# A change to a kernel

A Trainium2 kernel in raw Bass. Each change is traced through the code before it is run; then its result is given, and at the end why.

## The inputs

From the reference program:

~~~python
kernel_name = 'mk_dlrm_tower_d1_rec_r8_2e50d0'
~~~

The reference program's inputs, by name, type and shape:

~~~text
dense_ctx: float32 [2048, 16]
ids: int32 [2048, 27]
tbl_0: float32 [1250, 128]
tbl_1: float32 [12500, 128]
tbl_2: float32 [1000, 128]
tbl_3: float32 [1000, 128]
tbl_4: float32 [1250, 128]
tbl_5: float32 [1250, 128]
tbl_6: float32 [1000, 128]
tbl_7: float32 [1000, 128]
tbl_8: float32 [1000, 128]
tbl_9: float32 [125000, 128]
tbl_10: float32 [12500, 128]
tbl_11: float32 [12500, 128]
tbl_12: float32 [1000, 128]
tbl_13: float32 [12500, 128]
tbl_14: float32 [1250, 128]
tbl_15: float32 [12500, 128]
tbl_16: float32 [1000, 128]
tbl_17: float32 [1250, 128]
tbl_18: float32 [1250, 128]
tbl_19: float32 [1000, 128]
tbl_20: float32 [12500, 128]
tbl_21: float32 [1250, 128]
tbl_22: float32 [1000, 128]
tbl_23: float32 [12500, 128]
tbl_24: float32 [1000, 128]
tbl_25: float32 [12500, 128]
tbl_26: float32 [1000, 128]
W_top1: float32 [367, 512]
b_top1: float32 [512]
W_top2: float32 [512, 256]
b_top2: float32 [256]
W_top3: float32 [256, 1]
~~~

## The kernel

This version passes the check below.

~~~python
import concourse.bass as bass
from concourse import mybir
from contextlib import ExitStack
P = 128
BATCH, D = 2048, 128
FEATURES = 27
DENSE = 16
ONEHOT = [2, 3, 6, 7, 8, 12, 16, 19, 22, 24, 26]
GATHERED = [f for f in range(FEATURES) if f not in ONEHOT]
NG, NO = len(GATHERED), len(ONEHOT)
DMA_RING = 4096
BLK = 256
BLOCKS = BATCH // BLK
TILES = BLK // P
NT = BATCH // P
QUAD = 4
NQ = BLK // QUAD
PAD = P // QUAD
VOCAB = 1000
CHUNKS = 8
VP = VOCAB // CHUNKS
PART = 2
PARTS = CHUNKS // PART
MASK_RING = 5
FIRST_RING = MASK_RING + 4
FIRST_PARTS = NO * PARTS
IDB_RING = 3
GROUP = 4
NGR = NG // GROUP
SLOTS = GATHERED + ONEHOT
SLOT = FEATURES
RING = 5
PAIRS = (NO + 1) // 2
def lookup(b, f):
    return NO * b + f
def pair(b, v):
    return PAIRS * b + v
def mask_slot(n):
    return n % FIRST_RING if n < FIRST_PARTS else (n - FIRST_PARTS) % MASK_RING
def mask_before(n):
    return max((m + 1 for m in range(n) if mask_slot(m) == mask_slot(n)), default=0)
def group(t, g):
    return NGR * t + g
UNIT_Q = 8
UNITS = NQ // UNIT_Q
UNITS_TILE = UNITS // TILES
H1, H2 = 512, 256
M1, M2 = H1 // P, H2 // P
MLP_STEPS = M1 + M2 + 1
MLP_FREED = M2 + 1
STRIDE = FEATURES + 1
KMAX = 13
I_CHUNKS = [(0, 9), (9, 18), (18, 26)]
DENSE_HALF = DENSE // 2
DENSE_AT = 9 * KMAX
FAR_AT = 8 * KMAX
BIAS_AT = FAR_AT + 13
K_ROWS = [DENSE_AT + DENSE_HALF, DENSE_AT + DENSE_HALF, BIAS_AT + 1]
PARTS_UNTIL = [6, 12, 18, 24, 29, 34, 39, NO * PARTS]
SPLIT_Z_AT, LAYER1_AT, SPLIT_H1_AT, LAYER2_AT, LAYER3_AT = 3, (3, 4, 5, 6), (5, 7), 7, 0
LATE_LAYER2_AT, LATE_LAYER3_AT = 1, 2
LATE_LAYER1_AT = 5
LOAD_Z_AT = 1
GROUPS_AT = {0: 0, 1: 1, 2: 2, 3: 3}
FIRST_GROUPS_AT = {1: 0, 2: 1, 4: 2, 6: 3}
def unit_parts(u):
    return [(k // PARTS, k % PARTS) for k in range(PARTS_UNTIL[u - 1] if u > 0 else 0, PARTS_UNTIL[u])]
def build(nc, ids_gather, ids_onehot, dense, tables, w1, b1, w2, b2, w3, y):
    f32, f32r, i32 = mybir.dt.float32, mybir.dt.float32r, mybir.dt.int32
    ALU = mybir.AluOpType
    ACT = mybir.ActivationFunctionType
    dots_dram = nc.dram_tensor("dots_dram", (BLOCKS, P, FEATURES * NQ), f32).ap()
    with ExitStack() as ctx:
        def sb(name, shape, dt):
            return ctx.enter_context(nc.sbuf_tensor(name, shape, dt))
        def pb(name, shape):
            return ctx.enter_context(nc.psum_tensor(name, shape, f32))
        def sem(name):
            return ctx.enter_context(nc.semaphore(name))
        tab_hi = sb("tab_hi", [P, NO, CHUNKS, D], f32r)
        tab_lo = sb("tab_lo", [P, NO, CHUNKS, D], f32r)
        emb = sb("emb", [P, 2, BLK * SLOT], f32)
        rows = sb("rows", [P, RING, GROUP, D], f32)
        idx = sb("idx", [P, NG * NT], i32)
        idb = sb("idb", [P, IDB_RING, BLK], i32)
        mask = sb("mask", [P, MASK_RING, PART, BLK], f32r)
        dots = sb("dots", [P, 2, FEATURES * NQ], f32)
        zT = sb("zT", [P, 3, BLK], f32)
        z_hi = sb("z_hi", [P, 3, BLK], f32r)
        z_lo = sb("z_lo", [P, 3, BLK], f32r)
        w1_hi = sb("w1_hi", [P, 3, H1], f32r)
        w1_lo = sb("w1_lo", [P, 3, H1], f32r)
        w2_hi = sb("w2_hi", [P, M1, H2], f32r)
        w2_lo = sb("w2_lo", [P, M1, H2], f32r)
        w3_sb = sb("w3_sb", [P, M2], f32)
        b2_sb = sb("b2_sb", [P, M2], f32)
        h1_hi = sb("h1_hi", [P, M1, BLK], f32r)
        h1_lo = sb("h1_lo", [P, M1, BLK], f32r)
        h2 = sb("h2", [P, M2, BLK], f32)
        ident = sb("ident", [P, P], f32)
        cmp_i = sb("cmp_i", [P, CHUNKS], i32)
        cmp = sb("cmp", [P, CHUNKS], f32)
        STAGES = 6
        staged = [emb[0:VP, 1, k * CHUNKS * D:(k + 1) * CHUNKS * D] for k in range(STAGES)]
        first_idb = [dots[:, f // STAGES, f % STAGES * BLK:(f % STAGES + 1) * BLK].bitcast(i32) for f in range(NO)]
        masks_at = ([mask[:, k] for k in range(MASK_RING)]
                    + [x[:, 2 * k:2 * k + 2, :] for x in (h1_hi, h1_lo) for k in range(M1 // 2)])
        w1_staged = dots[:, 1, 0:3 * H1].rearrange("p (c n) -> p c n", c=3)
        w2_staged = [zT[:, c, :] for c in range(3)] + [h2[:, 0, :]]
        samples = [emb[:, k, :].rearrange("p (b s) -> p b s", s=SLOT) for k in range(2)]
        Y_ROWS, Y_COLS = PAD * (QUAD - 1) + 1, BLK // QUAD
        tile_ps = pb("tile_ps", [P, 2, 512])
        onehot_ps = pb("onehot_ps", [P, 2, 512])
        dots_ps = pb("dots_ps", [P, 2, 512])
        mlp_ps = pb("mlp_ps", [P, 2, 512])
        idx_in = sem("idx_in")
        table_in = [sem(f"table_in{f}") for f in range(NO)]
        first_idb_in = [sem(f"first_idb_in{f}") for f in range(NO)]
        idb_in = [sem(f"idb_in{k}") for k in range(IDB_RING)]
        w1_in = sem("w1_in")
        weights_in = sem("weights_in")
        gathered = [sem(f"gathered{k}") for k in range(RING)]
        ident_zeroed = sem("ident_zeroed")
        ident_ready = sem("ident_ready")
        cmp_iota = sem("cmp_iota")
        cmp_ready = sem("cmp_ready")
        hi_ready = sem("hi_ready")
        lo_ready = sem("lo_ready")
        dots_ps_zero = sem("dots_ps_zero")
        mask_ready = sem("mask_ready")
        mask_used = sem("mask_used")
        tile_ps_full = sem("tile_ps_full")
        tile_ps_empty = sem("tile_ps_empty")
        onehot_ps_empty = sem("onehot_ps_empty")
        dots_ps_full = sem("dots_ps_full")
        dots_ps_empty = sem("dots_ps_empty")
        mlp_ps_full = sem("mlp_ps_full")
        mlp_ps_empty = sem("mlp_ps_empty")
        dots_out = [sem(f"dots_out{k}") for k in range(2)]
        last_out = [sem(f"last_out{q}") for q in range(TILES)]
        z_in = [sem(f"z_in{c}") for c in range(3)]
        late_z_in = [sem(f"late_z_in{c}") for c in range(3)]
        late_dense_in = sem("late_dense_in")
        last_z_in = [sem(f"last_z_in{c}") for c in range(3)]
        dense_in = sem("dense_in")
        z_hi_ready = sem("z_hi_ready")
        z_split = sem("z_split")
        w1_hi_ready = sem("w1_hi_ready")
        w1_lo_ready = sem("w1_lo_ready")
        w2_hi_ready = sem("w2_hi_ready")
        w2_lo_ready = sem("w2_lo_ready")
        ones_ready = sem("ones_ready")
        h1_hi_ready = sem("h1_hi_ready")
        h1_split = sem("h1_split")
        relu2_half_done = sem("relu2_half_done")
        y_out = sem("y_out")
        block = ctx.enter_context(nc.Block())
        LAST = BLOCKS - 1
        LAST_HALF = FEATURES * NQ // TILES
        def dots_store(b, at, src, ng, s):
            dst = bass.AP(dots_dram.tensor, b * P * FEATURES * NQ + at + s * ng,
                          [[FEATURES * QUAD * ng, FEATURES], [QUAD * ng, FEATURES], [1, ng]])
            return dst, src[PAD * s:PAD * s + FEATURES, :].rearrange("p (j g) -> p j g", g=ng)
        def z_loads(b, at, cols, ng):
            row, first = QUAD * ng, b * P * FEATURES * NQ + at
            for c, (a, z) in enumerate(I_CHUNKS):
                yield c, zT[0:(z - a) * KMAX, c, cols], bass.AP(
                    dots_dram.tensor, first + (STRIDE * a + 1) * row,
                    [[row, KMAX], [STRIDE * row, z - a], [1, row]])
            yield 2, zT[FAR_AT:FAR_AT + 13, 2, cols], bass.AP(
                dots_dram.tensor, first + (KMAX + 1) * row, [[STRIDE * row, 13], [1, row]])
        def z_loads_tile(q):
            return z_loads(LAST, q * P * LAST_HALF, slice(q * P, (q + 1) * P), NQ // TILES)
        def dense_load(b):
            return (zT[DENSE_AT:DENSE_AT + DENSE_HALF, 0:2, :],
                    dense[:, b * BLK:(b + 1) * BLK].rearrange("(c p) x -> p c x", c=2))
        last_quarters = [ps[:, i, 0:BLK] for ps in (tile_ps, onehot_ps) for i in range(2)]
        def y_ps(b):
            return dots_ps if b == LAST - 1 else mlp_ps
        def hidden2(b):
            return h2 if b < LAST else zT
        def y_at(b):
            return h2[0:Y_ROWS, 0, 0:Y_COLS] if b < LAST else zT[0:Y_ROWS, 2, 0:Y_COLS]
        @block.sync
        def _(sp):
            def load_idb(b, f):
                n = lookup(b - 1, f)
                if n >= IDB_RING:
                    sp.wait_ge(mask_ready, FIRST_PARTS + PARTS * (n - IDB_RING + 1))
                sp.dma_start(idb[:, n % IDB_RING, :],
                             ids_onehot[f:f + 1, b * BLK:(b + 1) * BLK].broadcast_to([P, BLK])
                             ).then_inc(idb_in[n % IDB_RING], 16)
            def load_first_idb(f):
                sp.dma_start(first_idb[f], ids_onehot[f:f + 1, 0:BLK].broadcast_to([P, BLK])
                             ).then_inc(first_idb_in[f], 16)
            def load_table(f):
                if f >= STAGES:
                    sp.wait_ge(lo_ready, f - STAGES + 1)
                for a, z in ((0, 112), (112, VP)):
                    sp.dma_start(staged[f % STAGES][a:z, :],
                                 tables[ONEHOT[f]].rearrange("(p c) d -> p (c d)", c=CHUNKS)[a:z, :]
                                 ).then_inc(table_in[f], 16)
            def load_weights():
                sp.wait_ge(mask_ready, FIRST_PARTS)
                row = 0
                for c, rows_in in enumerate(K_ROWS[:2] + [BIAS_AT]):
                    sp.dma_start(w1_staged[0:rows_in, c, :], w1[row:row + rows_in, :]).then_inc(w1_in, 16)
                    row += rows_in
                sp.dma_start(w1_staged[BIAS_AT:BIAS_AT + 1, 2, :], b1).then_inc(w1_in, 16)
                for c in range(M1):
                    sp.dma_start(w2_staged[c], w2[c * P:(c + 1) * P, :]).then_inc(weights_in, 16)
                sp.dma_start(w3_sb[:, :], w3).then_inc(weights_in, 16)
                sp.dma_start(b2_sb[:, :], b2).then_inc(weights_in, 16)
            def load_dense(b):
                if b == 0:
                    sp.wait_ge(ones_ready, 1)
                else:
                    sp.wait_ge(z_split, 3 * b)
                sp.dma_start(*dense_load(b)).then_inc(dense_in, 16)
            def store_dots(b, at, src, ng, landed, samples_of_quad=range(QUAD)):
                for s in samples_of_quad:
                    sp.dma_start(*dots_store(b, at, src, ng, s)).then_inc(landed, 16)
            def store_y(b):
                sp.wait_ge(mlp_ps_empty, MLP_FREED * (b + 1) if b < LAST else MLP_FREED * (b + 1) - 1)
                sp.dma_start(y[0:1, b * BLK:(b + 1) * BLK].rearrange("o (q n) -> (o q) n", q=QUAD),
                             h2[0:Y_ROWS:PAD, 0, 0:Y_COLS] if b < LAST else zT[0:Y_ROWS:PAD, 2, 0:Y_COLS]
                             ).then_inc(y_out, 16)
            sp.dma_start(idx[:, :], ids_gather).then_inc(idx_in, 16)
            for f in range(NO):
                load_first_idb(f)
                load_table(f)
            for f in range(IDB_RING):
                load_idb(1, f)
            load_weights()
            for b in range(BLOCKS):
                if b > 0:
                    sp.wait_ge(dots_ps_empty, UNITS * b)
                    store_dots(b - 1, 0, dots[:, (b - 1) % 2, :], NQ, dots_out[(b - 1) % 2], range(QUAD // 2))
                if b < LAST:
                    load_idb(b + 1, IDB_RING)
                if b > 0:
                    store_dots(b - 1, 0, dots[:, (b - 1) % 2, :], NQ, dots_out[(b - 1) % 2],
                               range(QUAD // 2, QUAD))
                    load_dense(b - 1)
                if b < LAST:
                    load_idb(b + 1, IDB_RING + 1)
                if 2 <= b < LAST:
                    store_y(b - 2)
                if b < LAST:
                    for f in range(IDB_RING + 2, NO):
                        load_idb(b + 1, f)
                if b + 2 < BLOCKS:
                    for f in range(IDB_RING):
                        load_idb(b + 2, f)
            sp.wait_ge(dots_out[(LAST - 1) % 2], 16 * QUAD * ((LAST - 1) // 2 + 1))
            for c, dst, src in z_loads(LAST - 1, 0, slice(0, BLK), NQ):
                sp.dma_start(dst, src).then_inc(z_in[c], 16)
            for q in range(TILES):
                sp.wait_ge(dots_ps_empty, UNITS * LAST + UNITS_TILE * (q + 1))
                store_dots(LAST, q * P * LAST_HALF, dots[:, LAST % 2, q * LAST_HALF:(q + 1) * LAST_HALF],
                           NQ // TILES, last_out[q], range(QUAD) if q == 0 else range(QUAD // 2))
                if q == 0:
                    store_y(LAST - 2)
            sp.wait_ge(z_split, 3 * LAST)
            sp.wait_ge(last_out[TILES - 1], 16 * QUAD)
            for c, dst, src in z_loads_tile(TILES - 1):
                if c < 2:
                    sp.dma_start(dst, src).then_inc(last_z_in[c], 16)
            store_y(LAST - 1)
            sp.wait_ge(y_out, 16 * LAST)
            store_y(LAST)
            sp.wait_ge(y_out, 16 * BLOCKS)
        @block.gpsimd
        def _(pool):
            nc.gpsimd.iota(cmp_i[:, :], pattern=[[1, CHUNKS]], base=0, channel_multiplier=CHUNKS
                           ).then_inc(cmp_iota, 1)
            nc.gpsimd.memset(ident[:, :], 0.0).then_inc(ident_zeroed, 1)
            pool.wait_ge(ident_zeroed, 1)
            nc.gpsimd.affine_select(out=ident[:, :], in_=ident[:, :], compare_op=ALU.not_equal, fill=1.0,
                                    base=0, pattern=[[-1, P]], channel_multiplier=1).then_inc(ident_ready, 1)
            pool.wait_ge(ident_ready, 1)
            pool.wait_ge(idx_in, 16)
            for t in range(NT):
                for g in range(NGR):
                    n = group(t, g)
                    if n >= RING:
                        pool.wait_ge(tile_ps_full, n - RING + 1)
                    for i in range(GROUP):
                        feature, at = SLOTS[GROUP * g + i], GROUP * n + i
                        nc.gpsimd.indirect_dma_start(
                            rows[:, n % RING, i, :], None, tables[feature][:, :],
                            bass.IndirectOffsetOnAxis(idx[:, at:at + 1], 0)
                            ).then_inc(gathered[n % RING], 16)
            pool.wait_ge(z_split, 3 * LAST)
            nc.gpsimd.dma_start(*dense_load(LAST)).then_inc(late_dense_in, 16)
            pool.wait_ge(last_out[0], 16 * QUAD)
            for c, dst, src in z_loads_tile(0):
                nc.gpsimd.dma_start(dst, src).then_inc(late_z_in[c], 16)
            pool.wait_ge(last_out[TILES - 1], 16 * QUAD)
            for c, dst, src in z_loads_tile(TILES - 1):
                if c == 2:
                    nc.gpsimd.dma_start(dst, src).then_inc(last_z_in[c], 16)
        @block.scalar
        def _(act):
            def split_hi(f):
                act.wait_ge(table_in[f], 32)
                nc.scalar.copy(tab_hi[0:VP, f, :, :].rearrange("p c d -> p (c d)"), staged[f % STAGES]
                               ).then_inc(hi_ready, 1)
            def empty_onehot(b, v):
                a, z = 2 * v, min(2 * v + 2, NO)
                act.wait_ge(mask_used, PARTS * lookup(b, z))
                nc.scalar.copy(samples[b % 2][:, :, NG + a:NG + z],
                               onehot_ps[:, pair(b, v) % 2, 0:(z - a) * BLK].rearrange(
                                   "p (k b) -> p b k", k=z - a)
                               ).then_inc(onehot_ps_empty, 1)
            def empty_group(t, g):
                b, q, at = t // TILES, t % TILES, GROUP * g
                n = group(t, g)
                act.wait_ge(tile_ps_full, n + 1)
                nc.scalar.copy(samples[b % 2][:, q * P:(q + 1) * P, at:at + GROUP],
                               tile_ps[:, n % 2, :].rearrange("p (k b) -> p b k", k=GROUP)
                               ).then_inc(tile_ps_empty, 1)
            def empty_dots(b, u):
                act.wait_ge(dots_ps_full, UNITS * b + u + 1)
                if u == 0 and b == 1:
                    act.wait_ge(w1_lo_ready, 1)
                if u == 0 and b >= 2:
                    act.wait_ge(dots_out[b % 2], 16 * QUAD * (b // 2))
                if b < LAST:
                    dst = dots[:, b % 2, :].rearrange("p (j g) -> p j g", g=NQ)
                    at = u * UNIT_Q
                else:
                    q = u // UNITS_TILE
                    dst = dots[:, b % 2, :].rearrange("p (q j g) -> p q j g", q=TILES, j=FEATURES)[:, q]
                    at = u % UNITS_TILE * UNIT_Q
                nc.scalar.copy(dst[:, :, at:at + UNIT_Q],
                               dots_ps[:, u % 2, 0:UNIT_Q * FEATURES].rearrange("p (c j) -> p j c", c=UNIT_Q)
                               ).then_inc(dots_ps_empty, 1)
            def load_z(b):
                if b == 0:
                    act.wait_ge(ones_ready, 1)
                else:
                    act.wait_ge(z_split, 3 * b)
                act.wait_ge(dots_out[b % 2], 16 * QUAD * (b // 2 + 1))
                for c, dst, src in z_loads(b, 0, slice(0, BLK), NQ):
                    act.dma_start(dst, src).then_inc(z_in[c], 16)
            def relu1(b, k):
                act.wait_ge(mlp_ps_full, MLP_STEPS * b + 2 * k + 2)
                nc.scalar.activation(h1_hi[:, 2 * k:2 * k + 2, :].rearrange("p m b -> p (m b)"),
                                     mlp_ps[:, k, :], ACT.Relu).then_inc(h1_hi_ready, 1)
            def relu1_quarter(m):
                act.wait_ge(mlp_ps_full, MLP_STEPS * LAST + m)
                nc.scalar.activation(h1_hi[:, m, :], last_quarters[m], ACT.Relu).then_inc(h1_hi_ready, 1)
            def relu2(b):
                if 0 < b < LAST:
                    act.wait_ge(y_out, 16 * b)
                for m in range(M2 if b < LAST else M2 - 1):
                    act.wait_ge(mlp_ps_full, MLP_STEPS * b + M1 + m + 1)
                    nc.scalar.activation(hidden2(b)[:, m, :], mlp_ps[:, m, 0:BLK], ACT.Relu, bias=b2_sb[:, m:m + 1]
                                         ).then_inc(mlp_ps_empty, 1)
            def empty_y(b):
                act.wait_ge(mlp_ps_full, MLP_STEPS * (b + 1) + (M1 if b == LAST - 1 else 0))
                nc.scalar.copy(y_at(b), y_ps(b)[0:Y_ROWS, 0, 0:Y_COLS]).then_inc(mlp_ps_empty, 1)
            def split_w1_hi():
                act.wait_ge(w1_in, 16 * 4)
                for c in range(3):
                    moved = nc.scalar.copy(w1_hi[0:K_ROWS[c], c, :], w1_staged[0:K_ROWS[c], c, :])
                moved.then_inc(w1_hi_ready, 1)
            def split_w2_hi():
                act.wait_ge(weights_in, 16 * (M1 + 2))
                for c in range(M1):
                    moved = nc.scalar.copy(w2_hi[:, c, :], w2_staged[c])
                moved.then_inc(w2_hi_ready, 1)
            split_hi(0)
            split_hi(1)
            for f in range(NO):
                if f + 2 < NO:
                    split_hi(f + 2)
                if f % 2 == 1 or f == NO - 1:
                    empty_onehot(0, f // 2)
                if f in FIRST_GROUPS_AT:
                    empty_group(0, FIRST_GROUPS_AT[f])
            for b in range(BLOCKS):
                for u in range(UNITS):
                    t = TILES * b + u // UNITS_TILE + 1
                    g = GROUPS_AT[u % UNITS_TILE]
                    if t < NT:
                        if t == TILES and g == 0:
                            act.wait_ge(lo_ready, NO)
                        empty_group(t, g)
                    empty_dots(b, u)
                    if b < LAST:
                        for f, h in unit_parts(u):
                            if h == PARTS - 1 and (f % 2 == 1 or f == NO - 1):
                                if b == 0 and f == 1:
                                    act.wait_ge(lo_ready, NO)
                                empty_onehot(b + 1, f // 2)
                    if b == 0 and u == 4:
                        split_w1_hi()
                    if b == 0 and u == 5:
                        split_w2_hi()
                    if 0 < b < LAST and u == LOAD_Z_AT:
                        load_z(b - 1)
                    if 1 < b < LAST and u == LAYER3_AT:
                        empty_y(b - 2)
                    if b == LAST and u == LATE_LAYER2_AT:
                        relu2(b - 2)
                    if b == LAST and u == LATE_LAYER3_AT:
                        empty_y(b - 2)
                    if 0 < b < LAST:
                        for k in range(M1 // 2):
                            if u == LAYER1_AT[2 * k + 1]:
                                relu1(b - 1, k)
                        if u == LAYER2_AT and b < LAST - 1:
                            relu2(b - 1)
            act.wait_ge(dots_ps_empty, UNITS * BLOCKS)
            for s in range(QUAD // 2, QUAD):
                act.dma_start(*dots_store(LAST, (TILES - 1) * P * LAST_HALF, dots[:, LAST % 2, (TILES - 1) * LAST_HALF:],
                                          NQ // TILES, s)).then_inc(last_out[TILES - 1], 16)
            for k in range(M1 // 2):
                relu1(LAST - 1, k)
            relu2(LAST - 1)
            for m in range(M1):
                relu1_quarter(m)
            empty_y(LAST - 1)
            relu2(LAST)
            empty_y(LAST)
        @block.vector
        def _(dve):
            def masks(b, f, h):
                k = lookup(b - 1, f)
                if h == 0 and b == 0:
                    dve.wait_ge(first_idb_in[f], 16)
                if h == 0 and b > 0:
                    dve.wait_ge(idb_in[k % IDB_RING], 16 * (k // IDB_RING + 1))
                ids = first_idb[f] if b == 0 else idb[:, k % IDB_RING, :]
                n = PARTS * lookup(b, f) + h
                if mask_before(n) > 0:
                    dve.wait_ge(mask_used, mask_before(n))
                for c in range(PART):
                    at = h * PART + c
                    made = nc.vector.tensor_scalar(masks_at[mask_slot(n)][0:VP, c, :], ids[0:VP, :],
                                                   cmp[0:VP, at:at + 1], None, ALU.is_equal)
                made.then_inc(mask_ready, 1)
            def split_lo(f):
                dve.wait_ge(hi_ready, f + 1)
                nc.vector.tensor_tensor(
                    tab_lo[0:VP, f, :, :].rearrange("p c d -> p (c d)"), staged[f % STAGES],
                    tab_hi[0:VP, f, :, :].rearrange("p c d -> p (c d)").bitcast(f32),
                    ALU.subtract).then_inc(lo_ready, 1)
            def split_w1_lo():
                dve.wait_ge(w1_hi_ready, 1)
                for c in range(3):
                    made = nc.vector.tensor_tensor(w1_lo[0:K_ROWS[c], c, :], w1_staged[0:K_ROWS[c], c, :],
                                                   w1_hi[0:K_ROWS[c], c, :].bitcast(f32), ALU.subtract)
                made.then_inc(w1_lo_ready, 1)
            def split_w2_lo():
                dve.wait_ge(w2_hi_ready, 1)
                for c in range(M1):
                    made = nc.vector.tensor_tensor(w2_lo[:, c, :], w2_staged[c],
                                                   w2_hi[:, c, :].bitcast(f32), ALU.subtract)
                made.then_inc(w2_lo_ready, 1)
                dve.wait_ge(w2_lo_ready, 1)
                nc.vector.memset(zT[BIAS_AT // 32 * 32:P, 2, :], 1.0).then_inc(ones_ready, 1)
            def split_z(b, c):
                if c == 0:
                    dve.wait_ge(dense_in, 16 * (b + 1))
                dve.wait_ge(z_in[c], (32 if c == 2 else 16) * (b + 1))
                nc.vector.tensor_copy(z_hi[0:K_ROWS[c], c, :], zT[0:K_ROWS[c], c, :]
                                      ).then_inc(z_hi_ready, 1)
                dve.wait_ge(z_hi_ready, 3 * b + c + 1)
                nc.vector.tensor_tensor(z_lo[0:K_ROWS[c], c, :], zT[0:K_ROWS[c], c, :],
                                        z_hi[0:K_ROWS[c], c, :].bitcast(f32), ALU.subtract
                                        ).then_inc(z_split, 1)
            def split_z_tile(q, c):
                if q == 0:
                    if c == 0:
                        dve.wait_ge(late_dense_in, 16)
                    dve.wait_ge(late_z_in[c], 32 if c == 2 else 16)
                else:
                    dve.wait_ge(last_z_in[c], 32 if c == 2 else 16)
                k, cols = K_ROWS[c], slice(q * P, (q + 1) * P)
                nc.vector.tensor_copy(z_hi[0:k, c, cols], zT[0:k, c, cols]).then_inc(z_hi_ready, 1)
                dve.wait_ge(z_hi_ready, 3 * (LAST + q) + c + 1)
                nc.vector.tensor_tensor(z_lo[0:k, c, cols], zT[0:k, c, cols], z_hi[0:k, c, cols].bitcast(f32),
                                        ALU.subtract).then_inc(z_split, 1)
            def split_h1(b, k):
                dve.wait_ge(h1_hi_ready, M1 // 2 * b + k + 1)
                lo, hi = [x[:, 2 * k:2 * k + 2, :].rearrange("p m b -> p (m b)") for x in (h1_lo, h1_hi)]
                nc.vector.scalar_tensor_tensor(lo, mlp_ps[:, k, :], 0.0, hi.bitcast(f32), ALU.max,
                                               ALU.subtract).then_inc(h1_split, 1)
            def split_h1_quarter(m):
                dve.wait_ge(h1_hi_ready, M1 // 2 * LAST + m + 1)
                nc.vector.scalar_tensor_tensor(h1_lo[:, m, :], last_quarters[m], 0.0, h1_hi[:, m, :].bitcast(f32),
                                               ALU.max, ALU.subtract).then_inc(h1_split, 1)
            def relu2_half():
                dve.wait_ge(mlp_ps_full, MLP_STEPS * LAST + M1 + M2)
                nc.vector.tensor_scalar(hidden2(LAST)[:, 1, :], mlp_ps[:, 1, 0:BLK], b2_sb[:, 1:2], 0.0, ALU.add,
                                        ALU.max).then_inc(relu2_half_done, 1)
            dve.wait_ge(cmp_iota, 1)
            nc.vector.tensor_copy(cmp[:, :], cmp_i[:, :]).then_inc(cmp_ready, 1)
            nc.vector.memset(dots_ps[:, :, :], 0.0).then_inc(dots_ps_zero, 1)
            dve.wait_ge(cmp_ready, 1)
            for f in range(NO):
                for h in range(PARTS):
                    masks(0, f, h)
                    if f > 0 and h == PARTS // 2 - 1:
                        split_lo(f - 1)
            split_lo(NO - 1)
            for b in range(BLOCKS):
                for u in range(UNITS):
                    if b < LAST:
                        for i, (f, h) in enumerate(unit_parts(u)):
                            masks(b + 1, f, h)
                            if b > 0 and u == SPLIT_Z_AT and i % 2 == 1:
                                split_z(b - 1, i // 2)
                            if b > 0 and i == 1 and u in SPLIT_H1_AT:
                                split_h1(b - 1, SPLIT_H1_AT.index(u))
                    if b == 0 and u == 4:
                        split_w1_lo()
                    if b == 0 and u == 5:
                        split_w2_lo()
            for c in range(3):
                split_z(LAST - 1, c)
            for k in range(M1 // 2):
                split_h1(LAST - 1, k)
            for q in range(TILES):
                for c in range(3):
                    split_z_tile(q, c)
            for m in range(M1):
                split_h1_quarter(m)
            relu2_half()
        @block.tensor
        def _(pe):
            def onehot(b, f, h):
                n = pair(b, f // 2)
                if f % 2 == 0 and h == 0 and n >= 2:
                    pe.wait_ge(onehot_ps_empty, n - 1)
                if b == 0 and h == 0:
                    pe.wait_ge(lo_ready, f + 1)
                out = onehot_ps[:, n % 2, f % 2 * BLK:(f % 2 + 1) * BLK]
                k = PARTS * lookup(b, f) + h
                pe.wait_ge(mask_ready, k + 1)
                for c in range(PART):
                    at = h * PART + c
                    ones = masks_at[mask_slot(k)][0:VP, c, :]
                    nc.tensor.matmul(out, tab_hi[0:VP, f, at, :], ones, start=(at == 0), stop=False)
                    done = nc.tensor.matmul(out, tab_lo[0:VP, f, at, :], ones,
                                            start=False, stop=(at == CHUNKS - 1))
                done.then_inc(mask_used, 1)
            def tile_group(t, g):
                n = group(t, g)
                if n >= 2:
                    pe.wait_ge(tile_ps_empty, n - 1)
                pe.wait_ge(gathered[n % RING], 16 * GROUP * (n // RING + 1))
                for i in range(GROUP):
                    done = nc.tensor.transpose(tile_ps[:, n % 2, i * P:(i + 1) * P], rows[:, n % RING, i, :],
                                               ident[:, :])
                done.then_inc(tile_ps_full, 1)
            def dot_unit(b, u):
                n = UNITS * b + u
                if n >= 2:
                    pe.wait_ge(dots_ps_empty, n - 1)
                if u % UNITS_TILE == 0:
                    pe.wait_ge(tile_ps_empty, group(TILES * b + u // UNITS_TILE + 1, 0))
                    pe.wait_ge(onehot_ps_empty, pair(b + 1, 0))
                for i in range(UNIT_Q):
                    for s in range(QUAD):
                        sample = samples[b % 2][:, (u * UNIT_Q + i) * QUAD + s, 0:FEATURES]
                        done = nc.tensor.matmul(
                            dots_ps[PAD * s:PAD * s + FEATURES, u % 2, i * FEATURES:(i + 1) * FEATURES],
                            sample, sample, start=True, stop=True)
                done.then_inc(dots_ps_full, 1)
            def product(out, w_hi, w_lo, x_hi, x_lo, first, last):
                nc.tensor.matmul(out, w_hi, x_hi, start=first, stop=False)
                nc.tensor.matmul(out, w_lo, x_hi, start=False, stop=False)
                return nc.tensor.matmul(out, w_hi, x_lo, start=False, stop=last)
            def layer1(b, m):
                if m == 0 and b > 0:
                    pe.wait_ge(mlp_ps_empty, MLP_FREED * b)
                if m == 0 and b == 0:
                    pe.wait_ge(w1_lo_ready, 1)
                for c in range(3):
                    if m == 0:
                        pe.wait_ge(z_split, 3 * b + c + 1)
                    k, cols = K_ROWS[c], slice(m * P, (m + 1) * P)
                    done = product(mlp_ps[:, m // 2, m % 2 * BLK:(m % 2 + 1) * BLK],
                                   w1_hi[0:k, c, cols], w1_lo[0:k, c, cols],
                                   z_hi[0:k, c, :], z_lo[0:k, c, :], c == 0, c == 2)
                done.then_inc(mlp_ps_full, 1)
            def layer2(b):
                if b == 0:
                    pe.wait_ge(w2_lo_ready, 1)
                for m in range(M2):
                    for c in range(M1):
                        if m == 0 and c % 2 == 0:
                            pe.wait_ge(h1_split, M1 // 2 * b + c // 2 + 1)
                        cols = slice(m * P, (m + 1) * P)
                        done = product(mlp_ps[:, m, 0:BLK], w2_hi[:, c, cols], w2_lo[:, c, cols],
                                       h1_hi[:, c, :], h1_lo[:, c, :], c == 0, c == M1 - 1)
                    done.then_inc(mlp_ps_full, 1)
            def layer3(b):
                if b == 0:
                    pe.wait_ge(weights_in, 16 * (M1 + 2))
                pe.wait_ge(mlp_ps_empty, MLP_FREED * b + (M2 if b < LAST else M2 - 1))
                if b == LAST:
                    pe.wait_ge(relu2_half_done, 1)
                if b == LAST - 1:
                    pe.wait_ge(dots_ps_empty, UNITS * BLOCKS)
                for c in range(M2):
                    for q in range(QUAD):
                        if b < LAST:
                            at = q * NQ // QUAD
                            x = hidden2(b)[:, c, 0:BLK].rearrange("p (s g) -> p g s", s=QUAD)[:, at:at + NQ // QUAD, :]
                        else:
                            at = q % 2 * NQ // QUAD
                            x = hidden2(b)[:, c, q // 2 * P:(q // 2 + 1) * P].rearrange(
                                "p (s g) -> p g s", s=QUAD)[:, at:at + NQ // QUAD, :]
                        done = nc.tensor.matmul(y_ps(b)[PAD * q:PAD * q + 1, 0, 0:Y_COLS], w3_sb[:, c:c + 1], x,
                                                start=(c == 0), stop=(c == M2 - 1))
                done.then_inc(mlp_ps_full, 1)
            def last_layer1():
                pe.wait_ge(tile_ps_empty, group(NT, 0))
                for c in range(3):
                    pe.wait_ge(z_split, 3 * (LAST + TILES - 1) + c + 1)
                    for m in range(M1):
                        k, cols = K_ROWS[c], slice(m * P, (m + 1) * P)
                        done = product(last_quarters[m], w1_hi[0:k, c, cols], w1_lo[0:k, c, cols],
                                       z_hi[0:k, c, :], z_lo[0:k, c, :], c == 0, c == 2)
                        if c == 2:
                            done.then_inc(mlp_ps_full, 1)
            def last_layer2():
                pe.wait_ge(mlp_ps_empty, MLP_FREED * (LAST - 1) + M2)
                for c in range(M1):
                    pe.wait_ge(h1_split, M1 // 2 * LAST + c + 1)
                    for m in range(M2):
                        cols = slice(m * P, (m + 1) * P)
                        done = product(mlp_ps[:, m, 0:BLK], w2_hi[:, c, cols], w2_lo[:, c, cols],
                                       h1_hi[:, c, :], h1_lo[:, c, :], c == 0, c == M1 - 1)
                        if c == M1 - 1:
                            done.then_inc(mlp_ps_full, 1)
            pe.wait_ge(ident_ready, 1)
            for f in range(NO):
                for h in range(PARTS):
                    onehot(0, f, h)
                if f in FIRST_GROUPS_AT:
                    tile_group(0, FIRST_GROUPS_AT[f])
            pe.wait_ge(dots_ps_zero, 1)
            for b in range(BLOCKS):
                for u in range(UNITS):
                    t = TILES * b + u // UNITS_TILE + 1
                    if t < NT:
                        tile_group(t, GROUPS_AT[u % UNITS_TILE])
                    dot_unit(b, u)
                    if b < LAST:
                        for f, h in unit_parts(u):
                            onehot(b + 1, f, h)
                    if 1 < b < LAST and u == LAYER3_AT:
                        layer3(b - 2)
                    if b == LAST and u == LATE_LAYER2_AT:
                        layer2(b - 2)
                    if b == LAST and u == LATE_LAYER3_AT:
                        layer3(b - 2)
                    if b == LAST and u == LATE_LAYER1_AT:
                        for m in range(M1 // 2):
                            layer1(b - 1, m)
                    if 0 < b < LAST:
                        if u in LAYER1_AT:
                            layer1(b - 1, LAYER1_AT.index(u))
                        if u == LAYER2_AT and b < LAST - 1:
                            layer2(b - 1)
            for m in range(M1 // 2, M1):
                layer1(LAST - 1, m)
            layer2(LAST - 1)
            last_layer1()
            layer3(LAST - 1)
            last_layer2()
            layer3(LAST)
def pair_column(a, c):
    i, j = min(a, c), max(a, c)
    return j * (j - 1) // 2 + i
def layer1_rows():
    pairs = FEATURES * (FEATURES - 1) // 2
    def pair(row):
        return pair_column(SLOTS[row // FEATURES], SLOTS[row % FEATURES])
    order = []
    for c, (a, z) in enumerate(I_CHUNKS):
        order += [pair(STRIDE * i + k) for k in range(1, KMAX + 1) for i in range(a, z)]
        if c < 2:
            order += [pairs + c * DENSE_HALF + i for i in range(DENSE_HALF)]
    order += [pair(STRIDE * i + KMAX + 1) for i in range(13)]
    return order
def kernel(**inputs):
    import numpy as _np
    import concourse.bacc as _bacc
    from concourse import mybir as _mybir
    from concourse.bass_utils import run_bass_kernel_spmd as _run
    nc = _bacc.Bacc("TRN2", target_bir_lowering=False, num_devices=1,
                    dynamic_dma_scratch_size=DMA_RING)
    ids = _np.asarray(inputs["ids"])
    dense = _np.asarray(inputs["dense_ctx"])
    split = (BLOCKS - 1) * BLK
    arrays = {
        "ids_gather": _np.stack([ids[t * P:(t + 1) * P, f] for t in range(NT) for f in GATHERED], axis=1),
        "ids_onehot": ids[:, ONEHOT].T,
        "dense": _np.concatenate([
            dense[:split].reshape(BLOCKS - 1, NQ, QUAD, DENSE).transpose(3, 0, 2, 1).reshape(DENSE, -1),
            dense[split:].reshape(TILES, NQ // TILES, QUAD, DENSE).transpose(3, 0, 2, 1).reshape(DENSE, -1),
        ], axis=1),
        "w1": _np.asarray(inputs["W_top1"])[layer1_rows(), :],
        "b1": _np.asarray(inputs["b_top1"]).reshape(1, H1),
        "w2": _np.asarray(inputs["W_top2"]),
        "b2": _np.asarray(inputs["b_top2"]).reshape(M2, P).T,
        "w3": _np.asarray(inputs["W_top3"]).reshape(M2, P).T,
    }
    for f in range(FEATURES):
        arrays[f"tbl_{f}"] = _np.asarray(inputs[f"tbl_{f}"])
    arrays = {k: _np.ascontiguousarray(v) for k, v in arrays.items()}
    aps = {k: nc.dram_tensor(k, v.shape, _mybir.dt.from_np(v.dtype), kind="ExternalInput").ap()
           for k, v in arrays.items()}
    y = nc.dram_tensor("y", (1, BATCH), _mybir.dt.float32, kind="ExternalOutput").ap()
    build(nc, aps["ids_gather"], aps["ids_onehot"], aps["dense"], [aps[f"tbl_{f}"] for f in range(FEATURES)],
          aps["w1"], aps["b1"], aps["w2"], aps["b2"], aps["w3"], y)
    r = _run(nc, [arrays], core_ids=[0])
    return r.results[0]["y"].reshape(BATCH, 1)
~~~

## The check

Each version is built for the chip and then run in the instruction-level simulator with its race detector on. The run must end, and the outputs must be finite and agree with the reference within bounds. A version can fail by a data race, a semaphore race, a deadlock, NaN or inf, wrong values, a read of memory that it has not written, or a refusal by the build. The simulator fills memory that was never written with NaN and refuses most reads of bytes that still belong to an earlier tile. The race detector takes semaphore waits and drains, with what follows from them, as order. Queue order serves between TensorE's matmuls and transposes, except in the row-tile case below; on another engine it does not order a compute instruction's write after an earlier compute instruction's read, whatever the distance. It also counts as data races, when nothing orders them, two engines on one PSUM bank and 32-partition quadrant, reads included; two matmuls from different row tiles of one tiling mode into one bank and quadrant; and two Pool instructions in which different Q7 cores both read or both write the same 16 partitions, the cores being counted from each operand's start partition. A wait on an engine's compute instruction covers its earlier compute instructions. Most reads of SBUF or PSUM bytes last written under another tensor's name are refused, padding included.

## Change 1, to the kernel above

~~~diff
--- before.py
+++ after.py
@@ -24,6 +24,9 @@
 MASK_RING = 5
 FIRST_RING = MASK_RING + 4
 FIRST_PARTS = NO * PARTS
+ACT_FEATURES = [3, 5, 7, 9]
+ACT_PART = PARTS - 1
+IDS_RING = 4
 IDB_RING = 3
 GROUP = 4
 NGR = NG // GROUP
@@ -39,6 +42,12 @@
     return n % FIRST_RING if n < FIRST_PARTS else (n - FIRST_PARTS) % MASK_RING
 def mask_before(n):
     return max((m + 1 for m in range(n) if mask_slot(m) == mask_slot(n)), default=0)
+def by_act(b, f, h):
+    return b == 0 and h == ACT_PART and f in ACT_FEATURES
+def act_masks(f):
+    return sum(g <= f for g in ACT_FEATURES)
+def dve_masks(n):
+    return n - sum(PARTS * f + ACT_PART < n for f in ACT_FEATURES)
 def group(t, g):
     return NGR * t + g
 UNIT_Q = 8
@@ -102,7 +111,9 @@
         cmp = sb("cmp", [P, CHUNKS], f32)
         STAGES = 6
         staged = [emb[0:VP, 1, k * CHUNKS * D:(k + 1) * CHUNKS * D] for k in range(STAGES)]
-        first_idb = [dots[:, f // STAGES, f % STAGES * BLK:(f % STAGES + 1) * BLK].bitcast(i32) for f in range(NO)]
+        first_ids = h2[0:NO, 1, :].bitcast(i32)
+        first_idf, ident_r = z_hi[:, 0, :], z_lo[:, 0, 0:P]
+        first_idb = [dots[:, f // STAGES, f % STAGES * BLK:(f % STAGES + 1) * BLK] for f in range(NO)]
         masks_at = ([mask[:, k] for k in range(MASK_RING)]
                     + [x[:, 2 * k:2 * k + 2, :] for x in (h1_hi, h1_lo) for k in range(M1 // 2)])
         w1_staged = dots[:, 1, 0:3 * H1].rearrange("p (c n) -> p c n", c=3)
@@ -115,7 +126,14 @@
         mlp_ps = pb("mlp_ps", [P, 2, 512])
         idx_in = sem("idx_in")
         table_in = [sem(f"table_in{f}") for f in range(NO)]
-        first_idb_in = [sem(f"first_idb_in{f}") for f in range(NO)]
+        first_ids_in = sem("first_ids_in")
+        first_idf_zeroed = sem("first_idf_zeroed")
+        first_idf_ready = sem("first_idf_ready")
+        ident_r_ready = sem("ident_r_ready")
+        ids_ps_full = sem("ids_ps_full")
+        first_idb_ready = sem("first_idb_ready")
+        act_distance = sem("act_distance")
+        act_mask_ready = sem("act_mask_ready")
         idb_in = [sem(f"idb_in{k}") for k in range(IDB_RING)]
         w1_in = sem("w1_in")
         weights_in = sem("weights_in")
@@ -186,13 +204,10 @@
             def load_idb(b, f):
                 n = lookup(b - 1, f)
                 if n >= IDB_RING:
-                    sp.wait_ge(mask_ready, FIRST_PARTS + PARTS * (n - IDB_RING + 1))
+                    sp.wait_ge(mask_ready, dve_masks(FIRST_PARTS + PARTS * (n - IDB_RING + 1)))
                 sp.dma_start(idb[:, n % IDB_RING, :],
                              ids_onehot[f:f + 1, b * BLK:(b + 1) * BLK].broadcast_to([P, BLK])
                              ).then_inc(idb_in[n % IDB_RING], 16)
-            def load_first_idb(f):
-                sp.dma_start(first_idb[f], ids_onehot[f:f + 1, 0:BLK].broadcast_to([P, BLK])
-                             ).then_inc(first_idb_in[f], 16)
             def load_table(f):
                 if f >= STAGES:
                     sp.wait_ge(lo_ready, f - STAGES + 1)
@@ -201,7 +216,8 @@
                                  tables[ONEHOT[f]].rearrange("(p c) d -> p (c d)", c=CHUNKS)[a:z, :]
                                  ).then_inc(table_in[f], 16)
             def load_weights():
-                sp.wait_ge(mask_ready, FIRST_PARTS)
+                sp.wait_ge(mask_ready, dve_masks(FIRST_PARTS))
+                sp.wait_ge(act_mask_ready, len(ACT_FEATURES))
                 row = 0
                 for c, rows_in in enumerate(K_ROWS[:2] + [BIAS_AT]):
                     sp.dma_start(w1_staged[0:rows_in, c, :], w1[row:row + rows_in, :]).then_inc(w1_in, 16)
@@ -225,9 +241,9 @@
                 sp.dma_start(y[0:1, b * BLK:(b + 1) * BLK].rearrange("o (q n) -> (o q) n", q=QUAD),
                              h2[0:Y_ROWS:PAD, 0, 0:Y_COLS] if b < LAST else zT[0:Y_ROWS:PAD, 2, 0:Y_COLS]
                              ).then_inc(y_out, 16)
+            sp.dma_start(first_ids, ids_onehot[:, 0:BLK]).then_inc(first_ids_in, 16)
             sp.dma_start(idx[:, :], ids_gather).then_inc(idx_in, 16)
             for f in range(NO):
-                load_first_idb(f)
                 load_table(f)
             for f in range(IDB_RING):
                 load_idb(1, f)
@@ -306,6 +322,21 @@
                 act.wait_ge(table_in[f], 32)
                 nc.scalar.copy(tab_hi[0:VP, f, :, :].rearrange("p c d -> p (c d)"), staged[f % STAGES]
                                ).then_inc(hi_ready, 1)
+            def act_mask(f):
+                n = PARTS * f + ACT_PART
+                slot = masks_at[mask_slot(n)][0:VP]
+                act.wait_ge(cmp_ready, 1)
+                act.wait_ge(first_idb_ready, f // 2 + 1)
+                if mask_before(n) > 0:
+                    act.wait_ge(mask_used, mask_before(n))
+                for c in range(PART):
+                    at = ACT_PART * PART + c
+                    far = nc.scalar.activation(slot[:, c, :], first_idb[f][0:VP, :], ACT.Abs,
+                                               bias=cmp[0:VP, at:at + 1], scale=-1.0)
+                far.then_inc(act_distance, 1)
+                act.wait_ge(act_distance, act_masks(f))
+                nc.scalar.activation(slot, slot.bitcast(f32), ACT.Relu, bias=1.0, scale=-1.0
+                                     ).then_inc(act_mask_ready, 1)
             def empty_onehot(b, v):
                 a, z = 2 * v, min(2 * v + 2, NO)
                 act.wait_ge(mask_used, PARTS * lookup(b, z))
@@ -371,15 +402,25 @@
                 for c in range(M1):
                     moved = nc.scalar.copy(w2_hi[:, c, :], w2_staged[c])
                 moved.then_inc(w2_hi_ready, 1)
-            split_hi(0)
-            split_hi(1)
+            def empty_ids(v):
+                a, z = 2 * v, min(2 * v + 2, NO)
+                act.wait_ge(ids_ps_full, z)
+                at = a % STAGES * BLK
+                nc.scalar.copy(dots[:, a // STAGES, at:at + (z - a) * BLK], mlp_ps[:, v % 2, 0:(z - a) * BLK]
+                               ).then_inc(first_idb_ready, 1)
+            empty_ids(0)
+            empty_ids(1)
             for f in range(NO):
-                if f + 2 < NO:
-                    split_hi(f + 2)
-                if f % 2 == 1 or f == NO - 1:
-                    empty_onehot(0, f // 2)
-                if f in FIRST_GROUPS_AT:
-                    empty_group(0, FIRST_GROUPS_AT[f])
+                split_hi(f)
+                if f + 2 < PAIRS:
+                    empty_ids(f + 2)
+                if f in ACT_FEATURES:
+                    act_mask(f)
+                if f > 0 and f % 2 == 0:
+                    empty_onehot(0, f // 2 - 1)
+                if f - 1 in FIRST_GROUPS_AT:
+                    empty_group(0, FIRST_GROUPS_AT[f - 1])
+            empty_onehot(0, PAIRS - 1)
             for b in range(BLOCKS):
                 for u in range(UNITS):
                     t = TILES * b + u // UNITS_TILE + 1
@@ -430,7 +471,7 @@
             def masks(b, f, h):
                 k = lookup(b - 1, f)
                 if h == 0 and b == 0:
-                    dve.wait_ge(first_idb_in[f], 16)
+                    dve.wait_ge(first_idb_ready, f // 2 + 1)
                 if h == 0 and b > 0:
                     dve.wait_ge(idb_in[k % IDB_RING], 16 * (k // IDB_RING + 1))
                 ids = first_idb[f] if b == 0 else idb[:, k % IDB_RING, :]
@@ -497,13 +538,20 @@
                 dve.wait_ge(mlp_ps_full, MLP_STEPS * LAST + M1 + M2)
                 nc.vector.tensor_scalar(hidden2(LAST)[:, 1, :], mlp_ps[:, 1, 0:BLK], b2_sb[:, 1:2], 0.0, ALU.add,
                                         ALU.max).then_inc(relu2_half_done, 1)
+            nc.vector.memset(first_idf, 0.0).then_inc(first_idf_zeroed, 1)
             dve.wait_ge(cmp_iota, 1)
             nc.vector.tensor_copy(cmp[:, :], cmp_i[:, :]).then_inc(cmp_ready, 1)
+            dve.wait_ge(first_idf_zeroed, 1)
+            dve.wait_ge(first_ids_in, 16)
+            nc.vector.tensor_copy(first_idf[0:NO, :], first_ids).then_inc(first_idf_ready, 1)
+            dve.wait_ge(ident_ready, 1)
+            nc.vector.tensor_copy(ident_r, ident[:, :]).then_inc(ident_r_ready, 1)
             nc.vector.memset(dots_ps[:, :, :], 0.0).then_inc(dots_ps_zero, 1)
             dve.wait_ge(cmp_ready, 1)
             for f in range(NO):
                 for h in range(PARTS):
-                    masks(0, f, h)
+                    if not by_act(0, f, h):
+                        masks(0, f, h)
                     if f > 0 and h == PARTS // 2 - 1:
                         split_lo(f - 1)
             split_lo(NO - 1)
@@ -540,7 +588,10 @@
                     pe.wait_ge(lo_ready, f + 1)
                 out = onehot_ps[:, n % 2, f % 2 * BLK:(f % 2 + 1) * BLK]
                 k = PARTS * lookup(b, f) + h
-                pe.wait_ge(mask_ready, k + 1)
+                if by_act(b, f, h):
+                    pe.wait_ge(act_mask_ready, act_masks(f))
+                else:
+                    pe.wait_ge(mask_ready, dve_masks(k + 1))
                 for c in range(PART):
                     at = h * PART + c
                     ones = masks_at[mask_slot(k)][0:VP, c, :]
@@ -639,10 +690,22 @@
                                        h1_hi[:, c, :], h1_lo[:, c, :], c == 0, c == M1 - 1)
                         if c == M1 - 1:
                             done.then_inc(mlp_ps_full, 1)
-            pe.wait_ge(ident_ready, 1)
+            def broadcast_ids(f):
+                if f >= IDS_RING:
+                    pe.wait_ge(first_idb_ready, f // 2 - 1)
+                nc.tensor.matmul(mlp_ps[:, f // 2 % 2, f % 2 * BLK:(f % 2 + 1) * BLK],
+                                 ident_r[:, f:f + 1].broadcast_to([P, P]), first_idf,
+                                 start=True, stop=True).then_inc(ids_ps_full, 1)
+            pe.wait_ge(ident_r_ready, 1)
+            pe.wait_ge(first_idf_ready, 1)
+            for f in range(2 * IDS_RING):
+                broadcast_ids(f)
             for f in range(NO):
                 for h in range(PARTS):
                     onehot(0, f, h)
+                if f == 0:
+                    for g in range(2 * IDS_RING, NO):
+                        broadcast_ids(g)
                 if f in FIRST_GROUPS_AT:
                     tile_group(0, FIRST_GROUPS_AT[f])
             pe.wait_ge(dots_ps_zero, 1)
~~~

### Trace

1. Hunks, in order.
   - Constants: `ACT_FEATURES = [3, 5, 7, 9]`, `ACT_PART = 3`, `IDS_RING = 4`.
   - Helpers: `by_act`, `act_masks`, `dve_masks`.
   - Views: `first_ids` on `h2[0:11, 1]`, `first_idf` on `z_hi[:, 0]`, `ident_r` on `z_lo[:, 0, 0:P]`. `first_idb` becomes f32 on `dots`.
   - Semaphores: 11 go, 8 come.
   - SP: waits of `load_idb` and `load_weights` recounted; 11 broadcast loads replaced by one load of [11, 256].
   - ACT: new `act_mask` and `empty_ids`; the first loop is reordered.
   - DVE: masks wait on `first_idb_ready`; new memset and copies; four masks skipped.
   - PE: mask wait chosen by `by_act`; `broadcast_ids` into `mlp_ps`; the `ident_ready` wait becomes `ident_r_ready`.

2. Counts. ACT masks are n = 4f+3 = 15, 23, 31, 39. `dve_masks(15)` = 15, `dve_masks(16)` = 15, `dve_masks(17)` = 16, `dve_masks(44)` = 40, and later values are n−4. DVE increments once per mask not skipped, so PE's wait `dve_masks(k + 1)` for k = 16 is 16, which is masks 0..14 and 16. `load_idb` with n = 3 waits 44+4−4 = 44, the first 40 plus the four parts of lookup 0 of block 1. The counts agree.

3. Does the broadcast give the right values? `ident_r[:, f:f+1].broadcast_to([P, P])` is a stationary [128, 128] with every column equal to e_f. The product puts `first_idf[f, n]` on all 128 output partitions. Rows 11..127 of `first_idf` are covered by `nc.vector.memset(first_idf, 0.0)`, then rows 0..10 by the copy after `first_idf_zeroed` and `first_ids_in` 16. K = 128 therefore reads no unwritten row. Ids up to 999 need 10 bits. The Trainium skill does not state the width of f32r; the kernel's hi/lo split implies fewer bits than fp32, and 10 bits losing accuracy would be surprising. All other terms are exact zeros.

4. The names. `first_ids` is written by DMA under `h2` and read under `h2`; `w2_staged` uses `h2[:, 0]`, which is disjoint. `first_idf` and `ident_r` are written by DVE under `z_hi` and `z_lo`. `ident_r` copies `ident` after `dve.wait_ge(ident_ready, 1)`, and PE waits `ident_r_ready`, so the transposes that read `ident` stay ordered through DVE.

5. Reuse of `z_hi` and `z_lo`. `split_z(0, 0)` writes them again. The last broadcast is issued before `onehot(0, 1, 0)`. DVE has by then waited `mask_used` well past 5, covering it. `relu2(0)` writes `h2[:, 1]` long after DVE's id read, through `h1_split` and the matmuls. Closed.

6. Banks of `mlp_ps`. f = 0,1 go to bank 0; 2,3 to bank 1; 4,5 to bank 0 after `first_idb_ready` ≥ 1; 6,7 to bank 1 after ≥ 2; 8,9 to bank 0 after ≥ 3; 10 to bank 1 after ≥ 4. `empty_ids(v)` waits `ids_ps_full` 2, 4, 6, 8, 10, 11, so both features of a bank are complete before the read. The second `start=True` in a bank clears bits, not data, as the Trainium skill's PSUM page says. `layer1(0, 0)` waits `w1_lo_ready`, which follows ACT's `w1_hi_ready`, issued after all six `empty_ids`.

7. Places in `dots`. v = 0,1,2 cover columns 0..1535 of half 0; v = 3,4,5 cover 0..1279 of half 1, matching `first_idb[f]`. Can `w1_staged` in half 1 be loaded too soon? `load_weights` waits `mask_ready` 40 and `act_mask_ready` 4, covering both readers and the earlier ACT writes. ACT's `empty_dots(0, 0)` overwrites half 0, which ACT itself read in `act_mask(3)`; queue order would not do. It waits `dots_ps_full`, and PE reached that after `act_mask_ready`, so the order exists.

8. Mask slots. n = 15 uses slot 6, previous 6, wait 7. n = 23 uses slot 5, wait 15. n = 31 uses slot 4, wait 23. n = 39 uses slot 3, wait 31. The next occupant of slot 6 is n = 24, whose DVE write waits `mask_used` 16. In block 1, n = 47 (slot 3) waits 40 and n = 48 (slot 4) waits 41. Every handover between DVE and ACT passes through PE.

9. Values of an ACT mask. Abs gives |p·8+at − id|; then Relu(1 − d) is 1 at d = 0 and 0 for any integer d ≥ 1, even if a distance is rounded. The Relu reads the slot on the same engine; `act.wait_ge(act_distance, act_masks(f))` takes 1, 2, 3, 4, one increment per feature, on the second Abs. The input is `slot.bitcast(f32)`, same name and place. `cmp_ready` is waited before `cmp` serves as bias. A bias of 1.0 and scale of −1.0 fit ACTIVATE, and the Trainium skill's ScalarE page lists abs and relu in every table set. How the builder supplies the 1.0 is not printed.

10. Does the new ACT order lock? ACT starts with `empty_ids(0)` and `(1)`, fed by PE's broadcasts 0..3; PE's 4..7 wait for those two only. PE then runs masks 0..3, needing `lo_ready` 1. DVE makes masks 0..5 and `split_lo(0)` once `hi_ready` is 1; ACT f = 0 supplies it. PE's broadcasts 8..10 wait counts 3, 4: ACT f = 0 and f = 1 supply them after table 1, with no dependence on PE beyond 8 broadcasts. ACT f = 2 waits `ids_ps_full` 10, then `mask_used` 8, which needs `lo_ready` 2; DVE reaches `split_lo(1)` after mask 9, which needs `mask_used` 1. Then `empty_group(0, 0)` waits `tile_ps_full` 1, after PE's f = 1.

11. Middle. ACT f = 3: `hi_ready` 4, `act_mask(3)` on `mask_used` 7, then group 1 after PE's f = 2, which needs `lo_ready` 3; DVE does that after mask 13 (`mask_used` 5). ACT f = 4: `empty_onehot(0, 1)` needs `mask_used` 16, so `lo_ready` 4, after mask 17 (`mask_used` 9); mask 15 is already made. PE f = 4 needs `onehot_ps_empty` 1, given at ACT f = 2. ACT f = 5: `act_mask(5)` needs 15, group 2 needs PE f = 4 and `lo_ready` 5, whose `hi_ready` 5 came at ACT f = 4. `tile_group(0, 2)` needs `tile_ps_empty` 1, held.

12. Last. ACT f = 7: group 3 needs PE f = 6 with `onehot_ps_empty` 2 (given at f = 4) and `lo_ready` 7. ACT f = 9: `act_mask(9)` needs 31. ACT f = 10: `hi_ready` 11 first, then `mask_used` 40; DVE's `split_lo(9)` follows mask 41, which needs 33. PE f = 10 needs `onehot_ps_empty` 4, given at ACT f = 8. The closing `empty_onehot(0, 5)` needs 44 and `split_lo(10)`, free. Table 6's load waits `lo_ready` 1. The groups go out at ACT f = 2, 3, 5, 7, in order. No cycle.

13. Legality. The DVE memset writes f32r directly, while the old memsets wrote f32; the Trainium skill does not say whether a memset may have that dtype. The stationary operand has column step 0, inside the range −1,023 to 1,024 given for fast weight load; nothing printed settles f32r with it. These remain open risks of refusal, not findings. The Abs input is SBUF f32 and the `empty_ids` output is f32 into SBUF, both ordinary.

14. Weighing. No race, cycle or wrong value appears. The riskiest new access is the second use of `mlp_ps` banks by the broadcasts, closed by `pe.wait_ge(first_idb_ready, f // 2 - 1)`. What is left is a possible build refusal over the f32r memset or the step-0 stationary operand. The forecast is a pass.

Verdict before the run: it passes the check (chance of passing: 77 in 100).

### Result

The version was refused by the build.

~~~text
AssertionError: memset: ap has dtype dt.float32r, which MEMSET cannot write (the compiler back end fails NEFF generation with NCC_IXCG864, an ISA check); memset a float32 bitcast of the access pattern instead, ap.bitcast(dt.float32), which fills it with the constant's float32 bits (a float32r matmul truncates the low 12 mantissa bits of whatever the tile holds)
  line 785, in kernel: build(nc, aps["ids_gather"], aps["ids_onehot"], aps["dense"], [aps[f"tbl_{f}"] for f in range(FEATURES)],
  line 469, in build: @block.vector
  line 541, in _: nc.vector.memset(first_idf, 0.0).then_inc(first_idf_zeroed, 1)
~~~

## Trying a fix

Step 13 names this risk: line 541, `nc.vector.memset(first_idf, 0.0)`, writes `z_hi[:, 0, :]` as float32r, which MEMSET cannot write (NCC_IXCG864). The repair must keep all 128 rows zeroed under `z_hi`, so only the memset's view becomes float32. The other printed memsets already have float32 outputs.

~~~diff
--- before.py
+++ after.py
@@ -539,5 +539,5 @@
                 nc.vector.tensor_scalar(hidden2(LAST)[:, 1, :], mlp_ps[:, 1, 0:BLK], b2_sb[:, 1:2], 0.0, ALU.add,
                                         ALU.max).then_inc(relu2_half_done, 1)
-            nc.vector.memset(first_idf, 0.0).then_inc(first_idf_zeroed, 1)
+            nc.vector.memset(first_idf.bitcast(f32), 0.0).then_inc(first_idf_zeroed, 1)
             dve.wait_ge(cmp_iota, 1)
             nc.vector.tensor_copy(cmp[:, :], cmp_i[:, :]).then_inc(cmp_ready, 1)
~~~

The float32 view covers the same bytes of `z_hi`, and zero has the same bits in both types, so the matmul still reads zeros in rows 11 to 127. Counts and space stay as they were. The build stopped at line 541, so a later refusal could be hidden: the step-0 stationary operand, or how `bias=1.0` is supplied to the Relu. The order traced in steps 10 to 12 shows no cycle, so a pass is likelier. Chance of passing: 80 in 100.

The patched version passed the check.

The run confirms that the float32 view removes the refusal, and that neither the step-0 stationary operand nor `bias=1.0` brings another; the patched version was not run on a chip. The patch cures the fault for the check: the fill now has a dtype that MEMSET can write, with the same bytes, increment and wait. It gives up no overlap and no part of the change, and no other printed memset needs mending.

## Why change 1 failed

The rule that decides comes from the build's message: a memset's output must not be float32r, whatever the constant, and a float32 view of the same bytes is filled instead. A view takes its dtype from the tensor it is cut from, here `z_hi`, unless it is bitcast. Before the change no memset touched a float32r tile; the existing ones filled `ident`, `dots_ps` and `zT`, all f32, which kept these lines legal.

On a chip. The build refuses this version, so no program exists and nothing reaches a chip.

The trace in hindsight. Step 13 met the exact line and then left it open: "The DVE memset writes f32r directly, while the old memsets wrote f32". It called this one of the "open risks of refusal, not findings", and step 14 turned the open question into a forecast of a pass. That forecast needed a dtype legal for copies, subtractions and comparisons to be legal for a fill too.

The printed code gave a warning rather than a proof: before the change its f32r tiles are written by copies, activations and ALU operations, and none by a memset. A new pairing of instruction and output dtype had no support in the code, and it deserved more weight than the chance given.

Step 13's other risk, the step-0 stationary operand, did not cause a refusal: the patched version keeps it. The recounted numbers of steps 2, 6, 8 and 10 to 12 hold.

To carry over. When a change fills a float32r tile or a view of one with a constant, check the memset's output dtype apart from the copies into the same tile. By the message, MEMSET cannot write float32r and needs a float32 bitcast of the access pattern.
